# Filter-transform prologue of the second-layer Winograd convolution: column loads, staging buffers and overlap with the first image

A Trainium2 kernel in raw Bass, reviewed for correctness before it was run.

## The reference

~~~python
import numpy as np
import jax
import jax.numpy as jnp
def _softmax(x, axis=-1):
    return jax.nn.softmax(x, axis=axis)
def _gelu(x):
    return jax.nn.gelu(x, approximate=True)
def _silu(x):
    return jax.nn.silu(x)
def _sigmoid(x):
    return jax.nn.sigmoid(x)
def _layernorm(x, axis=-1, eps=1e-5):
    m = jnp.mean(x, axis=axis, keepdims=True)
    v = jnp.var(x, axis=axis, keepdims=True)
    return (x - m) / jnp.sqrt(v + eps)
def _scatter_add(tgt, idx, src, axis=0):
    return tgt.at[idx].add(src)
def _segment_sum(src, seg, n):
    return jax.ops.segment_sum(src, seg, n)
kernel_name = 'mk_conv_preact_d2_conv_nchw512_f38dea'
def setup_inputs(seed: int = 0):
    np.random.seed(seed)
    _w = jnp.asarray
    def _rec_inputs():
        import jax
        import jax.numpy as jnp
        _gk = jax.random.key(seed)
        x = -0.0002928 + 1 * jax.random.normal(jax.random.fold_in(_gk, 1), (8, 512, 32, 32), jnp.float32)
        return x
    x = _rec_inputs()
    def _L0_conv_setup():
        import jax, jax.numpy as jnp
        import numpy as np
        NUM_HEADS = 8
        key = jax.random.key(seed)
        ks = jax.random.split(key, 7)
        C = 512
        x = jax.random.normal(ks[0], (8, C, 32, 32), dtype=jnp.float32)
        s = 1.0 / np.sqrt(C)
        Wq = jax.random.normal(ks[1], (C, C), dtype=jnp.float32) * s
        bq = jax.random.normal(ks[2], (C,), dtype=jnp.float32) * 0.02
        Wk = jax.random.normal(ks[3], (C, C), dtype=jnp.float32) * s
        bk = jax.random.normal(ks[4], (C,), dtype=jnp.float32) * 0.02
        Wv = jax.random.normal(ks[5], (C, C), dtype=jnp.float32) * s
        bv = jax.random.normal(ks[6], (C,), dtype=jnp.float32) * 0.02
        return {'x': x, 'Wq': Wq, 'bq': bq, 'Wk': Wk, 'bk': bk, 'Wv': Wv, 'bv': bv}
    _L0_conv_all = _L0_conv_setup()
    _L0_conv_in = {k: v for k, v in _L0_conv_all.items() if k in ('Wq', 'bq', 'Wk', 'bk', 'Wv', 'bv', )}
    del _L0_conv_all
    def _L1_conv_setup():
        import jax, jax.numpy as jnp
        import numpy as np
        from jax import lax
        def _get_mu(x):
            bs, depth, h, w = x.shape
            ix = jnp.arange(1, h + 1, dtype=x.dtype).reshape(1, 1, h, 1)
            iy = jnp.arange(1, w + 1, dtype=x.dtype).reshape(1, 1, 1, w)
            sumX = jnp.maximum(x.sum((2, 3)), 1e-09)
            mu_x = jnp.maximum(jnp.round((ix * x).sum((2, 3)) / sumX), 1.0)
            mu_y = jnp.maximum(jnp.round((iy * x).sum((2, 3)) / sumX), 1.0)
            lin = jnp.linspace(-1.0, 1.0, h, dtype=x.dtype)
            mu_xg = lin[(mu_x - 1.0).astype(jnp.int32)]
            mu_yg = lin[(mu_y - 1.0).astype(jnp.int32)]
            return (mu_xg, mu_yg)
        def _get_mask(x, mask_weight, filt):
            bs, depth, h, w = x.shape
            mu_x, mu_y = _get_mu(x)
            posX = jnp.linspace(-1.0, 1.0, h, dtype=x.dtype).reshape(1, 1, h, 1)
            posY = jnp.linspace(-1.0, 1.0, w, dtype=x.dtype).reshape(1, 1, 1, w)
            m = jnp.abs(posX - mu_x[:, :, None, None]) + jnp.abs(posY - mu_y[:, :, None, None])
            m = 1.0 - m * mask_weight.reshape(1, depth, 1, 1)
            m = jnp.maximum(m, -1.0)
            m = jnp.where(filt.reshape(1, depth, 1, 1) == 1.0, m, 1.0)
            return m
        key = jax.random.key(seed)
        k1, k2, k3, k4 = jax.random.split(key, 4)
        bs, depth, h, w = (32, 512, 28, 28)
        out_c, kh, kw = (512, 3, 3)
        x = jax.random.uniform(k1, (bs, depth, h, w), dtype=jnp.float32)
        weight = jax.random.normal(k2, (out_c, depth, kh, kw), dtype=jnp.float32) * 0.02
        bias = jax.random.normal(k3, (out_c,), dtype=jnp.float32) * 0.02
        mask_weight = jax.random.uniform(k4, (depth,), dtype=jnp.float32)
        filt = jnp.ones((depth, 1), dtype=jnp.float32)
        return {'x': x, 'weight': weight, 'bias': bias, 'mask_weight': mask_weight, 'filter': filt, 'padding': 1}
    _L1_conv_all = _L1_conv_setup()
    _L1_conv_in = {k: v for k, v in _L1_conv_all.items() if k in ('weight', 'bias', 'mask_weight', 'filter', )}
    del _L1_conv_all
    return {
        "x": x,
        "L0_conv_Wq": _L0_conv_in["Wq"],
        "L0_conv_bq": _L0_conv_in["bq"],
        "L0_conv_Wk": _L0_conv_in["Wk"],
        "L0_conv_bk": _L0_conv_in["bk"],
        "L0_conv_Wv": _L0_conv_in["Wv"],
        "L0_conv_bv": _L0_conv_in["bv"],
        "L1_conv_weight": _L1_conv_in["weight"],
        "L1_conv_bias": _L1_conv_in["bias"],
        "L1_conv_mask_weight": _L1_conv_in["mask_weight"],
        "L1_conv_filter": _L1_conv_in["filter"],
    }
def reference(x, L0_conv_Wq, L0_conv_bq, L0_conv_Wk, L0_conv_bk, L0_conv_Wv, L0_conv_bv, L1_conv_weight, L1_conv_bias, L1_conv_mask_weight, L1_conv_filter):
    import jax
    import jax.numpy as jnp
    def _L0_conv_ref(x, Wq, bq, Wk, bk, Wv, bv):
        import jax, jax.numpy as jnp
        import numpy as np
        NUM_HEADS = 8
        B, C, W, H = x.shape
        hd = C // NUM_HEADS
        S = W * H
        t = x.reshape(B, C, S).transpose(0, 2, 1)
        q = t @ Wq.T + bq
        k = t @ Wk.T + bk
        v = t @ Wv.T + bv
        q = q.reshape(B * NUM_HEADS, S, hd)
        k = k.reshape(B * NUM_HEADS, S, hd)
        v = v.reshape(B * NUM_HEADS, S, hd)
        scores = jnp.einsum('gqd,gkd->gqk', q, k) / jnp.sqrt(jnp.asarray(hd, x.dtype))
        attn = jax.nn.softmax(scores, axis=-1)
        wv = jnp.einsum('gqk,gkd->gqd', attn, v)
        wv = wv.reshape(B, S, NUM_HEADS, hd).transpose(0, 2, 3, 1)
        return wv.reshape(B, C, W, H)
    def _L1_conv_ref(x, weight, bias, mask_weight, filter, padding):
        import jax, jax.numpy as jnp
        import numpy as np
        from jax import lax
        def _get_mu(x):
            bs, depth, h, w = x.shape
            ix = jnp.arange(1, h + 1, dtype=x.dtype).reshape(1, 1, h, 1)
            iy = jnp.arange(1, w + 1, dtype=x.dtype).reshape(1, 1, 1, w)
            sumX = jnp.maximum(x.sum((2, 3)), 1e-09)
            mu_x = jnp.maximum(jnp.round((ix * x).sum((2, 3)) / sumX), 1.0)
            mu_y = jnp.maximum(jnp.round((iy * x).sum((2, 3)) / sumX), 1.0)
            lin = jnp.linspace(-1.0, 1.0, h, dtype=x.dtype)
            mu_xg = lin[(mu_x - 1.0).astype(jnp.int32)]
            mu_yg = lin[(mu_y - 1.0).astype(jnp.int32)]
            return (mu_xg, mu_yg)
        def _get_mask(x, mask_weight, filt):
            bs, depth, h, w = x.shape
            mu_x, mu_y = _get_mu(x)
            posX = jnp.linspace(-1.0, 1.0, h, dtype=x.dtype).reshape(1, 1, h, 1)
            posY = jnp.linspace(-1.0, 1.0, w, dtype=x.dtype).reshape(1, 1, 1, w)
            m = jnp.abs(posX - mu_x[:, :, None, None]) + jnp.abs(posY - mu_y[:, :, None, None])
            m = 1.0 - m * mask_weight.reshape(1, depth, 1, 1)
            m = jnp.maximum(m, -1.0)
            m = jnp.where(filt.reshape(1, depth, 1, 1) == 1.0, m, 1.0)
            return m
        mask = _get_mask(x, mask_weight, filter)
        x_relu = jnp.maximum(x * mask, 0.0)
        out = lax.conv_general_dilated(x_relu, weight, window_strides=(1, 1), padding=[(padding, padding), (padding, padding)], dimension_numbers=('NCHW', 'OIHW', 'NCHW'))
        return out + bias.reshape(1, -1, 1, 1)
    def _gn(v, G=32, eps=1e-5):
        B_, C_, H_, W_ = v.shape
        g = v.reshape(B_, G, C_ // G, H_, W_)
        m = jnp.mean(g, axis=(2, 3, 4), keepdims=True)
        s = jnp.var(g, axis=(2, 3, 4), keepdims=True)
        return ((g - m) / jnp.sqrt(s + eps)).reshape(v.shape)
    def _ln_c(v, eps=1e-6):
        m = jnp.mean(v, axis=1, keepdims=True)
        s = jnp.var(v, axis=1, keepdims=True)
        return (v - m) / jnp.sqrt(s + eps)
    def _ln_t(v, eps=1e-5):
        m = jnp.mean(v, axis=-1, keepdims=True)
        s = jnp.var(v, axis=-1, keepdims=True)
        return (v - m) / jnp.sqrt(s + eps)
    def _to_tokens(v):
        B_, C_, H_, W_ = v.shape
        return v.reshape(B_, C_, H_ * W_).transpose(0, 2, 1)
    def _from_tokens(t, like):
        B_, C_, H_, W_ = like.shape
        return t.transpose(0, 2, 1).reshape(B_, C_, H_, W_)
    x = x + _L0_conv_ref(_gn(x), L0_conv_Wq, L0_conv_bq, L0_conv_Wk, L0_conv_bk, L0_conv_Wv, L0_conv_bv)
    x = x + _L1_conv_ref(_gn(x), L1_conv_weight, L1_conv_bias, L1_conv_mask_weight, L1_conv_filter, 1)
    return x
_drawn_inputs = setup_inputs
def setup_inputs(seed=0):
    import zlib
    import numpy as np
    out = dict(_drawn_inputs(seed))
    spreads = {'L1_conv_filter': (1.0, 0.2)}
    factors = {'L0_conv_bq': 50.886, 'L0_conv_bk': 38.867, 'L0_conv_bv': 8.0, 'L1_conv_bias': 3.924}
    for name, (base, spread) in spreads.items():
        noise = np.random.default_rng([zlib.crc32(name.encode()), seed]).standard_normal(out[name].shape)
        drawn = base * np.exp(spread * noise) if base else spread * noise
        out[name] = jnp.asarray(drawn.astype(out[name].dtype))
    for name, factor in factors.items():
        out[name] = (out[name] * factor).astype(out[name].dtype)
    return out
~~~

## The kernel before

This version passed the check below.

Parts that the change does not touch are left out, as marked.

~~~python
from contextlib import ExitStack
import concourse.bass as bass
from concourse import mybir
F32 = mybir.dt.float32
F16 = mybir.dt.float16
I32 = mybir.dt.int32
ALU = mybir.AluOpType
ACT = mybir.ActivationFunctionType
AX = mybir.AxisListType
P = 128
B, C, HW = 8, 512, 32
S = HW * HW
NC = C // P
HALF = 512
TOK = 128
D = 64
SEG = C // D
HPI = S // TOK
HPH = HALF // TOK
GRP = 16
WSCALE = 256.0
EPS = 1e-5
ROUND = 12582912.0
MAGIC = float(0x5F3759DF)
UNITS = SEG
MAX_QUOTA = [2, 2, 3, 3, 3, 2, 1, 0]
C_ID, C_GRP, C_ONE, C_IOTA, C_POS, C_END = 0, 128, 256, 320, 352, 384
B_Q, B_K, B_CONV, B_MASKW, B_FILT = 0, 4, 8, 12, 16
# ... lines 29 to 50 left out
def build(nc, x, wqT, wkT, wvT, chan, bv, wc, const, out):
    x_img = x.rearrange("b (c p) s -> b p c s", p=P)
    out_img = out.rearrange("b (c p) s -> b p c s", p=P)
    x1 = nc.dram_tensor("x1_scratch", (B, C, S), F32, kind="Internal").ap()
    wc_img = wc.rearrange("k (c p) n -> k p c n", p=P)
    recip_row = nc.dram_tensor("recip_scratch", (2, 512), F32, kind="Internal").ap()
    x1_img = x1.rearrange("b (c p) s -> b p c s", p=P)
    top = ExitStack()
    with top:
        def sem(name):
            return top.enter_context(nc.semaphore(name))
        def sb(stack, name, shape, dt):
            return stack.enter_context(nc.sbuf_tensor(name, shape, dt))
# ... lines 64 to 83 left out
        bank = [top.enter_context(nc.psum_tensor(f"bank{k}", [P, 512], F32)) for k in range(8)]
# ... lines 85 to 138 left out
        STAT_STEPS = 2 * NC + NC + 3 + 3 + 12 + 1
        STAT_AGG = 3 * NC
        STAT_DEV = STAT_AGG + 3
# ... lines 142 to 174 left out
        PER_RING = HPI * (16 + 1 + 1) + 2 * HPH + 2
        def tokens(s):
            return s // HPH, slice((s % HPH) * TOK, (s % HPH + 1) * TOK)
        st1.close()
        st2 = top.enter_context(ExitStack())
        PW = HW + 2
        PAIR = HW // 2
        u_hi = sb(st2, "u_hi", [P, 4, 3, NC, C], F16)
        u_lo = sb(st2, "u_lo", [P, 4, 3, NC, C], F16)
        v_hi = sb(st2, "v_hi", [P, 4, NC, PW, PAIR], F16)
        v_lo = sb(st2, "v_lo", [P, 4, NC, PW, PAIR], F16)
        xo = [xs[:], w_mem[:, 0:2].rearrange("p a (b n) -> p (a b) n", n=S)]
        xo_pair = [v.rearrange("p c (n two) -> p c n two", two=2) for v in xo]
        r_pad = pad_mem[:, 0:NC * PW * PW].rearrange("p (c h w) -> p c h w", c=NC, w=PW)
        rows, cols, wrow, wcol = (tab_mem[:, k] for k in range(4))
        v32_v = mix_mem[:].rearrange("p (c h w) -> p c h w", c=NC, w=PAIR)
        mask_v = mix_mem[:, 0:2 * S].rearrange("p (a h w) -> p a h w", a=2, w=HW)
        g0 = [w_mem[:, ky].rearrange("p (c n) -> p c n", n=C) for ky in range(3)]
        tail = NC * PW * PAIR * 4 - 2 * NC * C
        g1, g2 = (v[:].rearrange("p a c h w -> p (a c h w)")[:, tail:].bitcast(F32)
                  .rearrange("p (c n) -> p c n", n=C) for v in (v_lo, v_hi))
        s2 = {n: sem(n) for n in (
            "g0_loaded0", "g0_loaded1", "g0_loaded2", "g1_loaded", "g2_loaded", "g_summed", "g_mixed", "u_cast", "u_split", "pad_clear", "x_in0", "x_in1",
            "sum2_full", "sum2_free", "mask_step", "tables", "r_normed", "bias_in", "mask_out", "mask_used",
            "relu_done", "v_made", "v_cast", "v_split", "conv_full", "conv_free", "y_stored0", "y_stored1")}
        MASK_STEPS = 2 * NC + 3 + 3 + 1 + 2 + 3 + 6 + 1
        V_OF = ((0, 2, ALU.subtract), (1, 3, ALU.subtract), (1, 2, ALU.add), (2, 1, ALU.subtract))
        Y_OF = (((0, 1),), ((1, -1),), ((0, 1), (1, 1)), ((0, 1), (1, -1)))
        GROUPS = 4 * NC
        READS = tuple(len(y) for y in Y_OF)
        IMG_READS = NC * sum(READS)
        def reads_to(pos, co):
            if pos < 0:
                return co + 1
            return 4 + NC * sum(READS[:pos]) + READS[pos] * (co + 1)
        block = top.enter_context(nc.Block())
        @block.sync
        def _(sp):
            sp.dma_start(cst[:], const).then_inc(s_const, 16)
            sp.dma_start(prm[:], chan).then_inc(s_const, 16)
            sp.dma_start(bv_row[:], bv.partition_broadcast(P)).then_inc(s_const, 16)
            sp.dma_start(xs[:], x_img[0]).then_inc(s1["x_loaded"], 16)
            for n, (k, w) in enumerate(((1, wkT), (0, wqT), (2, wvT))):
                if n == 2:
# ... lines 219 to 221 left out
            def move_qk(which, t, half, first=False):
                sp.wait_ge(s1["qk_split"], 2 + 8 * t + 4 * (which + 1))
                if not first:
                    sp.sem_inc(s_passed, 1)
                    sp.wait_ge(s1["exp_done"], 4 + 64 * (t - 1))
                hi_to = ((k_a, 0), (k_b, 0)) if which == 0 else ((q_a, 0), (q_a, D))
                lo_to = (k_a, D) if which == 0 else (q_b, 0)
                for e in range(2):
                    src = slice(e * D, (e + 1) * D)
# ... lines 231 to 249 left out
            def store_x1(t, img, half):
                sp.wait_ge(s1["resid_done"], 1 + 4 * (t + 1))
                sp.sem_inc(s_passed, 1)
                sp.dma_start(x1_img[img][:, :, half * HALF:(half + 1) * HALF], xr[:, half]).then_inc(s1["x1_stored"], 16)
            def slot(img, s, prev=True, nxt=True, more=True):
                t = img * 2 + s // HPH
                r = s % HPH
                if s == 1:
                    sp.wait_ge(s1["xn_hi"], 8 * (img + 1))
                    sp.dma_start(xs[:], x_img[img + 1] if more else x1_img[0]).then_inc(s1["x_loaded"], 16)
                if s == 5 and not more:
                    sp.wait_ge(s1["value_out"], B * HPI)
                    for ky in range(3):
                        sp.dma_start(g0[ky], wc_img[3 * ky]).then_inc(s2[f"g0_loaded{ky}"], 16)
                if r == 1 and (s < HPH or more):
                    move_qk(0, t + 1, 1 - s // HPH)
                if r == 2 and (s < HPH or more):
                    move_qk(1, t + 1, 1 - s // HPH)
                if r == 1 and (s < HPH or more):
                    sp.wait_ge(s1["x1_stored"], 16 + 16 * t)
                    if s < HPH:
                        src = x_img[img][:, :, HALF:S]
                    else:
                        src = x_img[img + 1][:, :, 0:HALF]
                    sp.dma_start(xr[:, 1 - s // HPH], src).then_inc(s1[f"xr_loaded{1 - s // HPH}"], 16)
# ... lines 275 to 278 left out
                if r == 0 and prev:
                    if s == 0:
                        store_x1(t - 1, img - 1, 1)
                    else:
                        store_x1(t - 1, img, 0)
            sp.sem_inc(s1["x1_stored"], 16)
            sp.wait_ge(s1["kb_clear"], 6)
            move_qk(0, 0, 0, first=True)
            move_qk(1, 0, 0, first=True)
            send_shift(0, 0)
            slot(0, 0, prev=False)
            with sp.Fori(0, B - 1) as i:
                for s in range(1, HPI):
                    slot(i, s)
                slot(i + 1, 0)
            for s in range(1, HPI):
                slot(B - 1, s, nxt=s < HPI - 1, more=False)
            send_sums(B * HPI - 1)
            sp.dma_start(g2, wc_img[2]).then_inc(s2["g2_loaded"], 16)
            store_x1(2 * B - 1, B - 1, 1)
            sp.wait_ge(s1["x1_stored"], 16 + 16 * 2 * B)
            sp.dma_start(g1, wc_img[1]).then_inc(s2["g1_loaded"], 16)
            for ky in range(1, 3):
                sp.wait_ge(s2["u_split"], 3 * ky + 2)
                sp.dma_start(g2, wc_img[3 * ky + 2]).then_inc(s2["g2_loaded"], 16)
                sp.wait_ge(s2["g_mixed"], 2 * ky)
                sp.dma_start(g1, wc_img[3 * ky + 1]).then_inc(s2["g1_loaded"], 16)
            sp.wait_ge(s2["u_split"], 12)
            sp.dma_start(xo[1], x1_img[1]).then_inc(s2["x_in1"], 16)
            def store_image(img, b, load):
                for co in range(NC):
                    sp.wait_ge(s2["conv_free"], IMG_READS * img + reads_to(3, co))
                    sp.dma_start(out_img[img][:, co], xo[b][:, co]).then_inc(s2[f"y_stored{b}"], 16)
                if load is not None:
                    sp.wait_ge(s2[f"y_stored{b}"], 16 * NC * load)
                    sp.dma_start(xo[b], x1_img[img + 2]).then_inc(s2[f"x_in{b}"], 16)
            with sp.Fori(0, B // 2 - 1) as j:
                for b in range(2):
                    store_image(j * 2 + b, b, j + 1)
            for b in range(2):
                store_image(B - 2 + b, b, None)
            for b in range(2):
                sp.wait_ge(s2[f"y_stored{b}"], 16 * NC * (B // 2))
        @block.tensor
        def _(pe):
            ring = Count(PER_RING)
            def take():
                pe.wait_ge(s1["ring_free"], ring.value() + 1)
                dst = v_ring[ring.n % 2]
                ring.n += 1
                return dst
            def stat_item(img, k):
                dst = take()
                pe.wait_ge(s_stat, img * STAT_STEPS + (STAT_AGG, STAT_DEV)[k])
                statistics_sum(pe, dst, k).then_inc(s1["ring_full"], 1)
            def project_qk(t, half, which, j, first=False):
# ... lines 335 to 337 left out
                if first:
                    dst = (qk_bank, pv_bank)[j % 2]
                    if which + j > 0:
                        pe.wait_ge(s1["qk_out"], 4 * which + j)
                else:
                    pe.wait_ge(s1["qk_out"], 8 * t + 4 * which + j + 1)
                steps = [(a, b, c) for c in range(NC) for a, b in
# ... lines 345 to 358 left out
            def max_tile(s, m):
                half, tok = tokens(s)
                dst = take()
                pe.matmul(dst[:].rearrange("p (k t) -> p k t", t=TOK), q_a[:, half, m // 2, tok],
                          k_a[:, half, 4 * (m % 2):4 * (m % 2) + 4, tok],
                          start=True, stop=True).then_inc(s1["ring_full"], 1)
            def shift_item(h):
                dst = take()
                pe.wait_ge(s1["min_done"], h + 1)
                pe.matmul(dst[0:SEG, 0:TOK], nmin[:], ident, start=True, stop=True).then_inc(s1["ring_full"], 1)
            def den_item(h, par):
                dst = take()
                pe.wait_ge(s1["sum0"], 7 + 7 * (h + 1))
                pe.matmul(dst[0:D, :], ones, psum_acc[:, par, 0], start=True, stop=True)
                pe.wait_ge(s1["sum1"], 7 + 7 * (h + 1))
                pe.matmul(dst[D:P, :], ones, psum_acc[:, par, 1], start=True, stop=True).then_inc(s1["ring_full"], 1)
            def scores(h, s, u, part):
                half, tok = tokens(s)
# ... lines 377 to 385 left out
            def weigh(h, s, kc):
# ... lines 387 to 389 left out
                for e in range(2):
                    pe.wait_ge(s1["exp_done"], 4 + 16 * h + 2 * kc + e + 1)
                    pe.matmul(pv_bank[e * D:(e + 1) * D, :], val[:, s // HPH, s % HPH, kc * D:(kc + 1) * D],
                              prob[:, (2 * kc + e) % 8], start=(kc == 0),
                              stop=(kc == SEG - 1)).then_inc(s1["pv_done"], 1)
            def slot(img, s, prev=True, nxt=True, more=True):
                h = img * HPI + s
                t = img * 2 + s // HPH
# ... lines 398 to 431 left out
            pe.sem_inc(s1["pv_done"], 8)
            pe.sem_inc(s2["conv_full"], GROUPS)
            pe.wait_ge(s_const, 48)
            stat_item(0, 0)
            stat_item(0, 1)
            for which in range(2):
                pe.wait_ge(s1["w_split"], which + 1)
                for j in range(NC):
                    project_qk(0, 0, which, j, first=True)
            pe.wait_ge(s1["w_split"], 3)
            for g in range(HPH):
# ... lines 443 to 447 left out
            slot(0, 0, prev=False)
            with pe.Fori(0, B - 1) as i:
                ring.loop(i)
                for s in range(1, HPI):
                    slot(i, s)
                slot(i + 1, 0)
            ring.done(B - 1)
            for s in range(1, HPI):
                slot(B - 1, s, nxt=s < HPI - 1, more=False)
            weigh(B * HPI - 1, HPI - 1, SEG - 1)
            den_item(B * HPI - 1, 1)
            pe.wait_ge(s1["pv_out"], B * HPI + 1)
            def stat2(img, k):
                pe.wait_ge(s2["sum2_free"], (img - 1) * 2 + k + 1)
                pe.wait_ge(s_stat, STAT_STEPS * B + img * STAT_STEPS + (STAT_AGG, STAT_DEV)[k])
                statistics_sum(pe, qk_bank, k).then_inc(s2["sum2_full"], 1)
            def convolve(img, more=True):
                for pos in range(4):
                    pe.wait_ge(s2["u_split"], (3, 10, 12, 12)[pos])
                    pe.wait_ge(s2["v_split"], img * 4 + pos + 2)
                    for co in range(NC):
                        pe.wait_ge(s2["conv_free"], IMG_READS * img + reads_to(pos - 1, co))
                        steps = [(ky, c, u, v) for ky in range(3) for c in range(NC) for u, v in
                                 ((u_hi, v_hi), (u_hi, v_lo), (u_lo, v_hi))]
                        for n, (ky, c, u, v) in enumerate(steps):
                            mm = pe.matmul(bank[co][:].rearrange("p (h w) -> p h w", w=PAIR),
                                           u[:, pos, ky, c, co * P:(co + 1) * P],
                                           v[:, pos, c, ky:ky + HW, :],
                                           start=(n == 0), stop=(n == len(steps) - 1))
                        mm.then_inc(s2["conv_full"], 1)
                        if more and pos * NC + co in (3, 4):
                            stat2(img + 1, pos * NC + co - 3)
            with pe.Fori(0, B - 1) as i:
                convolve(i)
            convolve(B - 1, more=False)
        @block.scalar
        def _(act):
            def normed(img, half, c, first=False):
                k = 4 * half + c
                act.wait_ge(s_stat, (img + 1) * STAT_STEPS)
                dst = xn32
                if first:
                    dst = psum_acc[:, c // 2, c % 2]
                    if half == 1:
                        act.wait_ge(s1["xn_split"], k - 1)
                else:
                    act.wait_ge(s1["xn_split"], img * 8 + k + 2)
                act.activation(dst, xs[:, c, half * HALF:(half + 1) * HALF], ACT.Identity,
# ... lines 496 to 498 left out
            def qk_evacuate(t, which, j, first=False):
                act.wait_ge(s1["qk_ready"], 8 * t + 4 * which + j + 1)
                act.wait_ge(s1["qk_split"], 8 * t + 4 * which + j + 1)
                col = (B_K, B_Q)[which] + j
                src = pv_bank if first and j % 2 else qk_bank
                act.activation(qk32[:, j % 2], src[:], ACT.Identity, bias=prm[:, col:col + 1],
                               scale=1.0 / WSCALE).then_inc(s1["qk_full"], 1)
# ... lines 506 to 509 left out
            def exp_tile(h, u, e):
                act.wait_ge(s1["scores_full"], 16 * h + 2 * u + e + 1)
                act.wait_ge(s1["pv_done"], 16 * h + 2 * u + e + 1)
                act.wait_ge(s1[f"sum{e}"], 7 * h + (u + 4 if u < 4 else 7 + max(u - 4, 1)))
                act.activation(prob[:, (2 * u + e) % 8], sc_bank[(2 * u + e) % 4][:], ACT.Exp,
                               scale=float(D) ** -0.5).then_inc(s1["exp_done"], 1)
            def evacuate_pv(h):
                act.wait_ge(s1["pv_done"], 8 + 16 * (h + 1))
                act.wait_ge(s1["o_done"], h + 1)
                act.activation(pv_sb[:], pv_bank[:], ACT.Copy).then_inc(s1["pv_out"], 1)
            def norm_chunk(img, b, c):
                act.activation(r_pad[:, c, 1:HW + 1, 1:HW + 1], xo[b][:, c].rearrange("p (h w) -> p h w", w=HW),
                               ACT.Identity, bias=nbias[:, c:c + 1], scale=rstd[:, c:c + 1])\
                    .then_inc(s2["r_normed"], 1)
# ... lines 524 to 527 left out
            def relu(img, c):
                act.wait_ge(s2["mask_used"], 4 * img + c + 1)
                act.activation(r_pad[:, c, 1:HW + 1, 1:HW + 1], r_pad[:, c, 1:HW + 1, 1:HW + 1], ACT.Relu)\
                    .then_inc(s2["relu_done"], 1)
            def cast_v(img, pos):
                act.wait_ge(s2["v_made"], 4 * img + pos + 2)
                act.wait_ge(s2["conv_full"], GROUPS * img + NC * (pos + 1))
                act.activation(v_hi[:, pos], v32_v, ACT.Copy).then_inc(s2["v_cast"], 1)
            def slot(img, s, prev=True, more=True):
                h = img * HPI + s
                t = img * 2 + s // HPH
                r = s % HPH
                for u in range(UNITS):
# ... lines 541 to 550 left out
                    if s == 4 and not more and u < 4:
                        if u == 0:
                            act.wait_ge(s_stat, STAT_STEPS * (B + 1))
                            act.wait_ge(s2["pad_clear"], 1)
                        norm_chunk(0, 0, u)
                    if s == 4 and not more and u >= 4:
# ... lines 557 to 563 left out
            for c in range(NC):
                normed(0, 0, c, first=True)
            for which in range(2):
                for j in range(NC):
                    qk_evacuate(0, which, j, first=True)
            for c in range(NC):
                normed(0, 1, c, first=True)
            slot(0, 0, prev=False)
            with act.Fori(0, B - 1) as i:
                for s in range(1, HPI):
                    slot(i, s)
                slot(i + 1, 0)
            for s in range(1, HPI):
                slot(B - 1, s, more=False)
            evacuate_pv(B * HPI - 1)
            def cast_filters(pos, ky):
                if pos == 0:
                    act.wait_ge(s2[f"g0_loaded{ky}"], 16)
                elif pos == 1:
                    act.wait_ge(s2["g2_loaded"], 16 * (ky + 1))
                else:
                    act.wait_ge(s2["g_mixed"], 2 * ky + (2 if pos == 2 else 1))
                act.activation(u_hi[:, pos, ky], g2 if pos % 2 else g0[ky], ACT.Copy,
                               scale=WSCALE if pos < 2 else WSCALE / 2).then_inc(s2["u_cast"], 1)
            def prepare(img, b):
                act.wait_ge(s_stat, STAT_STEPS * B + (img + 1) * STAT_STEPS)
                act.wait_ge(s2["v_made"], 4 * img + 1)
                for c in range(NC):
                    norm_chunk(img, b, c)
                for c in range(NC):
                    bias_chunk(img, b, c)
                for c in range(NC):
                    relu(img, c)
                for pos in range(3):
                    cast_v(img, pos)
            act.wait_ge(s1["sum1"], 7 + 7 * B * HPI)
            act.wait_ge(s1["den_out"], B * HPI)
            for ky in range(3):
                cast_filters(0, ky)
            cast_v(0, 0)
            for ky in range(3):
                cast_filters(1, ky)
                if ky == 1:
                    cast_v(0, 1)
                cast_filters(3, ky)
                cast_filters(2, ky)
            act.wait_ge(s2["u_split"], 12)
            act.sem_inc(s_passed, 1)
            cast_v(0, 2)
            with act.Fori(0, B // 2 - 1) as j:
                for b in range(2):
                    cast_v(j * 2 + b, 3)
                    prepare(j * 2 + b + 1, 1 - b)
            cast_v(B - 2, 3)
            prepare(B - 1, 1)
            cast_v(B - 1, 3)
        @block.gpsimd
        def _(pool):
            def add_tile(h, s, kc):
                pool.wait_ge(s1["exp_done"], 4 + 16 * h + 2 * kc + 2)
                acc = psum_acc[:, s % 2, 1]
                pool.wait_ge(s1["sum1"], 7 + 7 * h + kc - 1)
                in0 = prob[:, 1] if kc == 1 else acc
                nc.gpsimd.tensor_tensor(acc, in0, prob[:, (2 * kc + 1) % 8], ALU.add).then_inc(s1["sum1"], 1)
            def divide(h):
                pool.wait_ge(s1["pv_out"], 1 + h + 1)
                pool.wait_ge(s1["recip_in"], 32 * (h + 1))
                nc.gpsimd.tensor_tensor(den_sb[:], pv_sb[:], den_sb[:], ALU.mult).then_inc(s1["o_done"], 1)
            def residual(h, s):
                half, tok = tokens(s)
                pool.wait_ge(s1["o_done"], 1 + h + 1)
                o_v = den_sb[:].rearrange("p (j t) -> p j t", t=TOK)
                nc.gpsimd.tensor_tensor(xr[:, half, :, tok], xr[:, half, :, tok], o_v, ALU.add)\
                    .then_inc(s1["resid_done"], 1)
            def mask_chunk(img, c):
                if c == 0:
                    pool.wait_ge(s2["tables"], img + 1)
                    pool.wait_ge(s2["v_split"], 4 * img + 1)
                if c >= 2:
                    pool.wait_ge(s2["mask_used"], 4 * img + c - 1)
                nc.gpsimd.tensor_tensor(mask_v[:, c % 2], wrow[:, c].unsqueeze(2).broadcast_to([P, HW, HW]),
                                        wcol[:, c].unsqueeze(1).broadcast_to([P, HW, HW]), ALU.subtract)\
                    .then_inc(s2["mask_out"], 1)
            def slot(img, s, prev=True, more=True):
                h = img * HPI + s
                for u in range(UNITS):
                    if s == 3 and u == 4 and not more:
                        pool.wait_ge(s1["qk_moved"], 192 * 2 * B)
                        nc.gpsimd.memset(pad_mem[:], 0.0).then_inc(s2["pad_clear"], 1)
                    if s == 7 and 1 <= u < 5 and not more:
                        mask_chunk(0, u - 1)
                    if u == 0 and prev:
                        add_tile(h - 1, (s - 1) % HPI, SEG - 1)
# ... lines 657 to 660 left out
                    if u == 7 and prev:
                        if s % HPH == 1:
                            pool.wait_ge(s1[f"xr_loaded{s // HPH}"], 16 * (img + 1))
                        residual(h - 1, (s - 1) % HPI)
            nc.gpsimd.memset(k_b[D:P], 0.0).then_inc(s1["kb_clear"], 1)
            nc.gpsimd.memset(q_b[D:P], 0.0).then_inc(s1["kb_clear"], 1)
            pool.wait_ge(s1["kb_clear"], 2)
            nc.gpsimd.memset(k_b[D:D + 1], 8.0).then_inc(s1["kb_clear"], 4)
            pool.sem_inc(s1["sum1"], 7)
            pool.sem_inc(s1["resid_done"], 1)
            slot(0, 0, prev=False)
            with pool.Fori(0, B - 1) as i:
                for s in range(1, HPI):
                    slot(i, s)
                slot(i + 1, 0)
            for s in range(1, HPI):
                slot(B - 1, s, more=False)
            add_tile(B * HPI - 1, HPI - 1, SEG - 1)
            divide(B * HPI - 1)
            residual(B * HPI - 1, HPI - 1)
            for ky in range(3):
                pool.wait_ge(s2["g_summed"], ky + 1)
                pool.wait_ge(s2["g1_loaded"], 16 * (ky + 1))
                pool.wait_ge(s2["u_split"], 3 + 3 * ky + 1)
                nc.gpsimd.tensor_tensor(g2, g0[ky], g1, ALU.subtract).then_inc(s2["g_mixed"], 1)
                pool.wait_ge(s2["g_mixed"], 2 * ky + 1)
                nc.gpsimd.tensor_tensor(g0[ky], g0[ky], g1, ALU.add).then_inc(s2["g_mixed"], 1)
            with pool.Fori(1, B) as i:
                for c in range(NC):
                    mask_chunk(i, c)
        @block.vector
        def _(dve):
            ring = Count(PER_RING)
            step = Count(STAT_STEPS)
            def item():
                dve.wait_ge(s1["ring_full"], ring.value() + 1)
                src = v_ring[ring.n % 2]
                ring.n += 1
                return src
            moments, aggregate, centre, finish = statistics(dve, xs, step)
            def split_norm(img, half, c, first=False):
                src = psum_acc[:, c // 2, c % 2] if first else xn32
                k = 4 * half + c
                dve.wait_ge(s1["xn_ready"], img * 8 + k + 1)
                dve.wait_ge(s1["xn_hi"], img * 8 + k + 1)
                dve.tensor_tensor(xn_lo[:, half, c], src, xn_hi[:, half, c], ALU.subtract)\
                    .then_inc(s1["xn_split"], 1)
            def split_qk(t, which, j):
                n = 8 * t + 4 * which + j
                dve.wait_ge(s1["qk_full"], n + 1)
                dve.wait_ge(s1["qk_out"], 1 + n + 1)
                dve.tensor_tensor(qk_lo[:, which, j], qk32[:, j % 2], qk_hi[:, which, j], ALU.subtract)\
                    .then_inc(s1["qk_split"], 1)
            def add_tile(h, s, kc):
                dve.wait_ge(s1["exp_done"], 4 + 16 * h + 2 * kc + 1)
                acc = psum_acc[:, s % 2, 0]
                dve.wait_ge(s1["sum0"], 7 + 7 * h + kc - 1)
                in0 = prob[:, 0] if kc == 1 else acc
                dve.tensor_tensor(acc, in0, prob[:, (2 * kc) % 8], ALU.add).then_inc(s1["sum0"], 1)
            def max_item(h, m):
                src = item()
                if m == 0:
                    dve.wait_ge(s1["min_done"], h)
                dve.tensor_reduce(nmax[:, m // 2, m % 2:m % 2 + 1], src[:], AX.X, ALU.max, negate=True)\
                    .then_inc(s1["ring_free"], 1)
                if m == 15:
# ... lines 727 to 736 left out
            def value_item(h, half, g):
                src = item()
                dve.scalar_tensor_tensor(out=val[:, half, g], in0=src[:], scalar=1.0 / WSCALE, in1=bv_row[:],
                                         op0=ALU.mult, op1=ALU.add).then_inc(s1["value_out"], 1)
                dve.wait_ge(s1["value_out"], h + 1)
                dve.sem_inc(s1["ring_free"], 1)
# ... lines 743 to 766 left out
            def over_hw(v):
                return v.unsqueeze(2).broadcast_to([P, NC, HW])
            def sums(img, c):
                if c == 0:
                    dve.wait_ge(s2["r_normed"], 4 * img + 4)
# ... lines 772 to 774 left out
                chain(dve.tensor_reduce(cols[:, c], v.rearrange("p h w -> p w h"), AX.X, ALU.add))
            def make_tables():
                sync()
                chain(dve.tensor_tensor(wrow, rows, iota, ALU.mult))
# ... lines 779 to 809 left out
                dve.sem_inc(s2["tables"], 1)
            def mask_chunk(img, c):
                dve.wait_ge(s2["mask_out"], 4 * img + c + 1)
                v = r_pad[:, c, 1:HW + 1, 1:HW + 1]
                dve.scalar_tensor_tensor(out=v, in0=mask_v[:, c % 2], scalar=-1.0, in1=v,
                                         op0=ALU.max, op1=ALU.mult).then_inc(s2["mask_used"], 1)
            def make_v(img, pos):
                if pos == 0:
                    dve.wait_ge(s2["relu_done"], 4 * img + 4)
# ... lines 819 to 821 left out
                dve.tensor_tensor(v32_v, d[a], d[b], op).then_inc(s2["v_made"], 1)
            def slot(img, s, prev=True, nxt=True, more=True):
                h = img * HPI + s
                t = img * 2 + s // HPH
# ... lines 826 to 894 left out
            for n, k in enumerate((1, 0, 2)):
# ... lines 896 to 900 left out
                dve.scalar_tensor_tensor(out=lo, in0=src, scalar=WSCALE, in1=hi,
                                         op0=ALU.mult, op1=ALU.subtract).then_inc(s1["w_split"], 1)
                if n == 0:
                    for c in range(NC):
                        split_norm(0, 0, c, first=True)
                if n == 1:
                    split_qk(0, 0, 0)
            for n in range(1, 2 * NC):
                split_qk(0, n // NC, n % NC)
            for g in range(HPH):
                split_norm(0, 1, g, first=True)
                value_item(g, 0, g)
            for m in range(16):
                max_item(0, m)
            shift_item(0, 0)
            slot(0, 0, prev=False)
            with dve.Fori(0, B - 1) as i:
                ring.loop(i)
                step.loop(i)
                for s in range(1, HPI):
                    slot(i, s)
                slot(i + 1, 0)
            ring.done(B - 1)
            step.done(B - 1)
            for s in range(1, HPI):
                slot(B - 1, s, nxt=s < HPI - 1, more=False)
            add_tile(B * HPI - 1, HPI - 1, SEG - 1)
            den_item(B * HPI - 1)
            invert_sums(B * HPI - 1)
            step.per = 2 * STAT_STEPS
            mstep.per = 2 * MASK_STEPS
            def split_filters(pos, ky, k):
                dve.wait_ge(s2["u_cast"], k + 1)
                dve.scalar_tensor_tensor(out=u_lo[:, pos, ky], in0=g2 if pos % 2 else g0[ky],
                                         scalar=WSCALE if pos < 2 else WSCALE / 2,
                                         in1=u_hi[:, pos, ky], op0=ALU.mult, op1=ALU.subtract)\
                    .then_inc(s2["u_split"], 1)
            def moments2(img, b, loads):
                dve.wait_ge(s2[f"x_in{b}"], 16 * loads)
                moments, aggregate, _, _ = statistics(dve, xo[b], step)
                for c in range(NC):
                    moments(c)
                aggregate()
            def group_sum(img, k):
                dve.wait_ge(s2["sum2_full"], (img - 1) * 2 + k + 1)
                (centre, finish)[k](qk_bank)
                dve.wait_ge(s_stat, step.value())
                dve.sem_inc(s2["sum2_free"], 1)
            def split_v(img, pos):
                dve.wait_ge(s2["v_cast"], 4 * img + pos + 1)
                dve.tensor_tensor(v_lo[:, pos], v32_v, v_hi[:, pos], ALU.subtract).then_inc(s2["v_split"], 1)
            def add_group(img, b, n):
                pos, co = n // NC, n % NC
                dve.wait_ge(s2["conv_full"], GROUPS * (img + 1) + n + 1)
                if pos == 0 and co == 0:
                    dve.wait_ge(s2["bias_in"], 4 * img + 4)
                dve.wait_ge(s2["conv_free"], IMG_READS * img + reads_to(pos - 1, co))
                for odd, factor in Y_OF[pos]:
                    y = xo_pair[b][:, co, :, odd]
                    dve.scalar_tensor_tensor(out=y, in0=bank[co][:], scalar=factor / WSCALE, in1=y,
                                             op0=ALU.mult, op1=ALU.add).then_inc(s2["conv_free"], 1)
            def image(img, b, loads=None):
                make_v(img, 3)
                add_group(img, b, 0)
                split_v(img, 3)
                for n in range(1, GROUPS):
                    add_group(img, b, n)
                    if loads is None:
                        continue
                    if n == 1:
                        moments2(img + 1, 1 - b, loads)
                    if n == 3:
                        group_sum(img + 1, 0)
                    if n == 4:
                        group_sum(img + 1, 1)
                    if n == 5:
                        for c in range(NC):
                            sums(img + 1, c)
                    if n == 6:
                        make_tables()
                    if 7 <= n < 9:
                        mask_chunk(img + 1, 2 * n - 14)
                        mask_chunk(img + 1, 2 * n - 13)
                    if n >= 11 and n < 14:
                        split_v(img + 1, n - 11)
                    if n >= 10 and n < 13:
                        make_v(img + 1, n - 10)
            dve.wait_ge(s1["sum1"], 7 + 7 * B * HPI)
            for ky in range(3):
                split_filters(0, ky, ky)
            split_v(0, 0)
            for ky in range(3):
                dve.wait_ge(s2["g2_loaded"], 16 * (ky + 1))
                dve.tensor_tensor(g0[ky], g0[ky], g2, ALU.add).then_inc(s2["g_summed"], 1)
                split_filters(1, ky, 3 + 3 * ky)
                if ky == 0:
                    make_v(0, 1)
                if ky == 1:
                    split_v(0, 1)
                split_filters(3, ky, 4 + 3 * ky)
                split_filters(2, ky, 5 + 3 * ky)
            make_v(0, 2)
            split_v(0, 2)
            with dve.Fori(0, B // 2 - 1) as j:
                step.loop(j)
                mstep.loop(j)
                image(j * 2, 0, j + 1)
                image(j * 2 + 1, 1, j + 1)
            step.done(B // 2 - 1)
            mstep.done(B // 2 - 1)
            image(B - 2, 0, B // 2)
            image(B - 1, 1)
_INS = ["x", "wqT", "wkT", "wvT", "chan", "bv", "wc", "const"]
def constants(np):
    c = np.zeros((P, C_END), np.float32)
    c[:, C_ID:C_ID + P] = np.eye(P)
    c[:, C_GRP:C_GRP + P] = np.kron(np.eye(P // GRP), np.full((GRP, GRP), 1.0 / GRP))
    c[:, C_ONE:C_ONE + D] = 1.0
    c[:, C_IOTA:C_IOTA + HW] = np.arange(1, HW + 1)
    c[:, C_POS:C_POS + HW] = np.linspace(-1.0, 1.0, HW)
    return c
def kernel(**inputs):
    import numpy as np
    import concourse.bacc as bacc
    from concourse.bass_utils import run_bass_kernel_spmd
    a = {k: np.asarray(v) for k, v in inputs.items()}
# ... lines 1027 to 1040 left out
    args = [nc.dram_tensor(k, arrays[k].shape, mybir.dt.from_np(arrays[k].dtype), kind="ExternalInput").ap()
            for k in _INS]
    out = nc.dram_tensor("out", (B, C, S), F32, kind="ExternalOutput").ap()
    build(nc, *args, out)
    r = run_bass_kernel_spmd(nc, [arrays], core_ids=[0])
    return r.results[0]["out"].reshape(B, C, HW, HW)
~~~

## The change

The change lets TensorE begin position 1 of the first image's convolution earlier. All three column-2 filters are loaded and split first, and only then are the column-1 filters brought in to form positions 3 and 2. Two staging buffers, `g12[0]` and `g12[1]`, alternate by `ky`; VectorE forms the difference, GpSimd forms the sum, and both are interleaved with `add_group` of image 0. Image 0 is therefore peeled out of the loops of TensorE, ScalarE and VectorE, with its own schedule for preparing image 1.

~~~diff
--- before.py
+++ after.py
@@ -190,17 +190,20 @@
         v32_v = mix_mem[:].rearrange("p (c h w) -> p c h w", c=NC, w=PAIR)
         mask_v = mix_mem[:, 0:2 * S].rearrange("p (a h w) -> p a h w", a=2, w=HW)
         g0 = [w_mem[:, ky].rearrange("p (c n) -> p c n", n=C) for ky in range(3)]
         tail = NC * PW * PAIR * 4 - 2 * NC * C
-        g1, g2 = (v[:].rearrange("p a c h w -> p (a c h w)")[:, tail:].bitcast(F32)
-                  .rearrange("p (c n) -> p c n", n=C) for v in (v_lo, v_hi))
+        g12 = [v[:].rearrange("p a c h w -> p (a c h w)")[:, tail:].bitcast(F32)
+               .rearrange("p (c n) -> p c n", n=C) for v in (v_hi, v_lo)]
+        def filter_at(pos, ky):
+            return (g0[ky], g12[ky % 2], g0[ky], g12[(ky + 1) % 2])[pos]
         s2 = {n: sem(n) for n in (
-            "g0_loaded0", "g0_loaded1", "g0_loaded2", "g1_loaded", "g2_loaded", "g_summed", "g_mixed", "u_cast", "u_split", "pad_clear", "x_in0", "x_in1",
+            "g0_loaded0", "g0_loaded1", "g0_loaded2", "g12_loaded0", "g12_loaded1", "g_summed", "g_less", "g_mixed", "u_cast", "u_split", "pad_clear", "x_in0", "x_in1",
             "sum2_full", "sum2_free", "mask_step", "tables", "r_normed", "bias_in", "mask_out", "mask_used",
             "relu_done", "v_made", "v_cast", "v_split", "conv_full", "conv_free", "y_stored0", "y_stored1")}
         MASK_STEPS = 2 * NC + 3 + 3 + 1 + 2 + 3 + 6 + 1
         V_OF = ((0, 2, ALU.subtract), (1, 3, ALU.subtract), (1, 2, ALU.add), (2, 1, ALU.subtract))
         Y_OF = (((0, 1),), ((1, -1),), ((0, 1), (1, 1)), ((0, 1), (1, -1)))
+        FIRST_STATS = 6
         GROUPS = 4 * NC
         READS = tuple(len(y) for y in Y_OF)
         IMG_READS = NC * sum(READS)
         def reads_to(pos, co):
@@ -293,19 +296,25 @@
                 slot(i + 1, 0)
             for s in range(1, HPI):
                 slot(B - 1, s, nxt=s < HPI - 1, more=False)
             send_sums(B * HPI - 1)
-            sp.dma_start(g2, wc_img[2]).then_inc(s2["g2_loaded"], 16)
+            def load_column(kx, ky):
+                sp.dma_start(g12[ky % 2], wc_img[3 * ky + kx]).then_inc(s2[f"g12_loaded{ky % 2}"], 16)
+            load_column(2, 0)
             store_x1(2 * B - 1, B - 1, 1)
             sp.wait_ge(s1["x1_stored"], 16 + 16 * 2 * B)
-            sp.dma_start(g1, wc_img[1]).then_inc(s2["g1_loaded"], 16)
+            load_column(2, 1)
+            sp.wait_ge(s2["u_split"], 4)
+            sp.wait_ge(s2["g_summed"], 1)
+            load_column(2, 2)
+            sp.wait_ge(s2["u_split"], 6)
+            load_column(1, 0)
             for ky in range(1, 3):
-                sp.wait_ge(s2["u_split"], 3 * ky + 2)
-                sp.dma_start(g2, wc_img[3 * ky + 2]).then_inc(s2["g2_loaded"], 16)
-                sp.wait_ge(s2["g_mixed"], 2 * ky)
-                sp.dma_start(g1, wc_img[3 * ky + 1]).then_inc(s2["g1_loaded"], 16)
-            sp.wait_ge(s2["u_split"], 12)
-            sp.dma_start(xo[1], x1_img[1]).then_inc(s2["x_in1"], 16)
+                sp.wait_ge(s2["u_split"], 6 + 2 * ky - 1)
+                load_column(1, ky)
+                if ky == 2:
+                    sp.wait_ge(s2["u_split"], 10)
+                    sp.dma_start(xo[1], x1_img[1]).then_inc(s2["x_in1"], 16)
             def store_image(img, b, load):
                 for co in range(NC):
                     sp.wait_ge(s2["conv_free"], IMG_READS * img + reads_to(3, co))
                     sp.dma_start(out_img[img][:, co], xo[b][:, co]).then_inc(s2[f"y_stored{b}"], 16)
@@ -460,11 +469,11 @@
             def stat2(img, k):
                 pe.wait_ge(s2["sum2_free"], (img - 1) * 2 + k + 1)
                 pe.wait_ge(s_stat, STAT_STEPS * B + img * STAT_STEPS + (STAT_AGG, STAT_DEV)[k])
                 statistics_sum(pe, qk_bank, k).then_inc(s2["sum2_full"], 1)
-            def convolve(img, more=True):
+            def convolve(img, more=True, stats=3):
                 for pos in range(4):
-                    pe.wait_ge(s2["u_split"], (3, 10, 12, 12)[pos])
+                    pe.wait_ge(s2["u_split"], (3, 6, 12, 12)[pos])
                     pe.wait_ge(s2["v_split"], img * 4 + pos + 2)
                     for co in range(NC):
                         pe.wait_ge(s2["conv_free"], IMG_READS * img + reads_to(pos - 1, co))
                         steps = [(ky, c, u, v) for ky in range(3) for c in range(NC) for u, v in
@@ -474,11 +483,12 @@
                                            u[:, pos, ky, c, co * P:(co + 1) * P],
                                            v[:, pos, c, ky:ky + HW, :],
                                            start=(n == 0), stop=(n == len(steps) - 1))
                         mm.then_inc(s2["conv_full"], 1)
-                        if more and pos * NC + co in (3, 4):
-                            stat2(img + 1, pos * NC + co - 3)
-            with pe.Fori(0, B - 1) as i:
+                        if more and pos * NC + co in (stats, stats + 1):
+                            stat2(img + 1, pos * NC + co - stats)
+            convolve(0, stats=FIRST_STATS)
+            with pe.Fori(1, B - 1) as i:
                 convolve(i)
             convolve(B - 1, more=False)
         @block.scalar
         def _(act):
@@ -579,12 +589,12 @@
             def cast_filters(pos, ky):
                 if pos == 0:
                     act.wait_ge(s2[f"g0_loaded{ky}"], 16)
                 elif pos == 1:
-                    act.wait_ge(s2["g2_loaded"], 16 * (ky + 1))
+                    act.wait_ge(s2[f"g12_loaded{ky % 2}"], 16 * (ky // 2 + 1))
                 else:
-                    act.wait_ge(s2["g_mixed"], 2 * ky + (2 if pos == 2 else 1))
-                act.activation(u_hi[:, pos, ky], g2 if pos % 2 else g0[ky], ACT.Copy,
+                    act.wait_ge(s2["g_mixed" if pos == 2 else "g_less"], ky + 1)
+                act.activation(u_hi[:, pos, ky], filter_at(pos, ky), ACT.Copy,
                                scale=WSCALE if pos < 2 else WSCALE / 2).then_inc(s2["u_cast"], 1)
             def prepare(img, b):
                 act.wait_ge(s_stat, STAT_STEPS * B + (img + 1) * STAT_STEPS)
                 act.wait_ge(s2["v_made"], 4 * img + 1)
@@ -602,21 +612,21 @@
                 cast_filters(0, ky)
             cast_v(0, 0)
             for ky in range(3):
                 cast_filters(1, ky)
-                if ky == 1:
-                    cast_v(0, 1)
+            cast_v(0, 1)
+            for ky in range(3):
                 cast_filters(3, ky)
                 cast_filters(2, ky)
             act.wait_ge(s2["u_split"], 12)
             act.sem_inc(s_passed, 1)
             cast_v(0, 2)
+            cast_v(0, 3)
+            prepare(1, 1)
             with act.Fori(0, B // 2 - 1) as j:
                 for b in range(2):
-                    cast_v(j * 2 + b, 3)
-                    prepare(j * 2 + b + 1, 1 - b)
-            cast_v(B - 2, 3)
-            prepare(B - 1, 1)
+                    cast_v(j * 2 + b + 1, 3)
+                    prepare(j * 2 + b + 2, b)
             cast_v(B - 1, 3)
         @block.gpsimd
         def _(pool):
             def add_tile(h, s, kc):
@@ -678,14 +688,10 @@
             add_tile(B * HPI - 1, HPI - 1, SEG - 1)
             divide(B * HPI - 1)
             residual(B * HPI - 1, HPI - 1)
             for ky in range(3):
-                pool.wait_ge(s2["g_summed"], ky + 1)
-                pool.wait_ge(s2["g1_loaded"], 16 * (ky + 1))
-                pool.wait_ge(s2["u_split"], 3 + 3 * ky + 1)
-                nc.gpsimd.tensor_tensor(g2, g0[ky], g1, ALU.subtract).then_inc(s2["g_mixed"], 1)
-                pool.wait_ge(s2["g_mixed"], 2 * ky + 1)
-                nc.gpsimd.tensor_tensor(g0[ky], g0[ky], g1, ALU.add).then_inc(s2["g_mixed"], 1)
+                pool.wait_ge(s2["g_less"], ky + 1)
+                nc.gpsimd.tensor_tensor(g0[ky], g0[ky], g12[ky % 2], ALU.add).then_inc(s2["g_mixed"], 1)
             with pool.Fori(1, B) as i:
                 for c in range(NC):
                     mask_chunk(i, c)
         @block.vector
@@ -930,9 +936,9 @@
             step.per = 2 * STAT_STEPS
             mstep.per = 2 * MASK_STEPS
             def split_filters(pos, ky, k):
                 dve.wait_ge(s2["u_cast"], k + 1)
-                dve.scalar_tensor_tensor(out=u_lo[:, pos, ky], in0=g2 if pos % 2 else g0[ky],
+                dve.scalar_tensor_tensor(out=u_lo[:, pos, ky], in0=filter_at(pos, ky),
                                          scalar=WSCALE if pos < 2 else WSCALE / 2,
                                          in1=u_hi[:, pos, ky], op0=ALU.mult, op1=ALU.subtract)\
                     .then_inc(s2["u_split"], 1)
             def moments2(img, b, loads):
@@ -989,27 +995,53 @@
             for ky in range(3):
                 split_filters(0, ky, ky)
             split_v(0, 0)
             for ky in range(3):
-                dve.wait_ge(s2["g2_loaded"], 16 * (ky + 1))
-                dve.tensor_tensor(g0[ky], g0[ky], g2, ALU.add).then_inc(s2["g_summed"], 1)
-                split_filters(1, ky, 3 + 3 * ky)
+                dve.wait_ge(s2[f"g12_loaded{ky % 2}"], 16 * (ky // 2 + 1))
+                dve.tensor_tensor(g0[ky], g0[ky], g12[ky % 2], ALU.add).then_inc(s2["g_summed"], 1)
                 if ky == 0:
                     make_v(0, 1)
-                if ky == 1:
-                    split_v(0, 1)
-                split_filters(3, ky, 4 + 3 * ky)
-                split_filters(2, ky, 5 + 3 * ky)
-            make_v(0, 2)
-            split_v(0, 2)
+                split_filters(1, ky, 3 + ky)
+            split_v(0, 1)
+            def less_column(ky):
+                dve.wait_ge(s2[f"g12_loaded{ky % 2}"], 16 * (3, 2, 4)[ky])
+                if ky > 0:
+                    dve.wait_ge(s2["g_mixed"], ky)
+                dve.tensor_tensor(filter_at(3, ky), g0[ky], g12[ky % 2], ALU.subtract).then_inc(s2["g_less"], 1)
+            for n in range(GROUPS):
+                add_group(0, 0, n)
+                if 1 <= n < 4:
+                    split_filters(3, n - 1, 4 + 2 * n)
+                    split_filters(2, n - 1, 5 + 2 * n)
+                if n < 3:
+                    less_column(n)
+                if n in (4, 6):
+                    make_v(0, 2 + (n - 4) // 2)
+                if n in (5, 7):
+                    split_v(0, 2 + (n - 5) // 2)
+                if n == 5:
+                    moments2(1, 1, 1)
+                if n in (6, 7):
+                    group_sum(1, n - 6)
+                if n == 8:
+                    for c in range(NC):
+                        sums(1, c)
+                if n == 9:
+                    make_tables()
+                if n in (10, 11):
+                    mask_chunk(1, 2 * n - 20)
+                    mask_chunk(1, 2 * n - 19)
+                if n >= 13:
+                    split_v(1, n - 13)
+                if 12 <= n < 15:
+                    make_v(1, n - 12)
             with dve.Fori(0, B // 2 - 1) as j:
                 step.loop(j)
                 mstep.loop(j)
-                image(j * 2, 0, j + 1)
                 image(j * 2 + 1, 1, j + 1)
+                image(j * 2 + 2, 0, j + 2)
             step.done(B // 2 - 1)
             mstep.done(B // 2 - 1)
-            image(B - 2, 0, B // 2)
             image(B - 1, 1)
 _INS = ["x", "wqT", "wkT", "wvT", "chan", "bv", "wc", "const"]
 def constants(np):
     c = np.zeros((P, C_END), np.float32)
~~~

## The check

The check is the build for the chip, then a run in the instruction-level simulator with its race detector on. The run must end, and the outputs must be finite and agree with the reference within bounds. The ways it can end:

A. it passes
B. a data race: two accesses to the same memory (SBUF, PSUM or DRAM) that nothing orders, a PSUM bank conflict among them
C. a semaphore race: a wait that different increments can meet, or an increment or clear that is not ordered with a wait and can change what the wait sees
D. deadlock or hang: instructions wait on each other for ever, whether the build finds the cycle, the simulator stops, or the run times out
E. NaN or inf turns up in an output or on the way
F. wrong values: finite, but they differ from the reference by more than the check allows
G. a read of memory that was never written or still holds another tile's data, or an access out of bounds
H. the build refuses the kernel: no space, an operand or instruction that the hardware rules do not allow, or a check of the builder such as low-precision accumulation
I. the chip stops the program with an error

## The review, before the run

**Staging buffers.** `tail` is 8704 − 4096 = 4608 fp16 elements and each position occupies 2176. So `g12[0]` and `g12[1]` lie in positions 2 and 3 of `v_hi` and `v_lo`, clear of positions 0 and 1, which TensorE reads meanwhile. They reuse the old `g2` and `g1` memory. The first loads stand at the same points in the SP stream, after `send_sums` and after all `x1_stored`.

`g12[0]` in order:
- Column (2,0) is read by the sum, cast 4 and split 4. The load of (2,2) waits for `u_split` 4 and `g_summed` 1.
- (2,2) is read up to split 6, and (1,0) waits for `u_split` 6.
- (1,0) is read by `less_column(0)` and by GpSimd. `less_column(1)` overwrites it after `g_mixed` 1.
- That difference is read by cast 9 and split 9, and (1,2) waits for `u_split` 9.
- (1,2) is last read before `g_mixed` 3, cast 12 and split 12. `cast_v(0, 2)` follows `act.wait_ge(s2["u_split"], 12)`.

`g12[1]` in order:
- (2,1) is read up to split 5. `less_column(0)` overwrites it after waiting for the load of (1,0), which itself waited for `u_split` 6, and cast 5 was already waited for.
- Split 7 releases it for (1,1).
- `less_column(2)` overwrites it after `g_mixed` 2.
- `split_v(0, 2)` at n = 5 waits for `cast_v(0, 2)`, so it comes after split 11.

**Load counts.** `g12_loaded0` reaches 16, 32, 48 and 64; `g12_loaded1` reaches 16 and 32. The waits `16 * (ky // 2 + 1)` and `16 * (3, 2, 4)[ky]` match. No two loads on one semaphore are in flight together.

**Cast and split order.** ScalarE casts positions 3 and 2 in pairs, giving `u_cast` 7 to 12. The split arguments `4 + 2 * n` and `5 + 2 * n` give k = 6 to 11, which match.

**`xo[1]` over `g0[0]` and `g0[1]`.** The load waits for `u_split` 10, which is `split_filters(2, 1)`. By then GpSimd's sums, the casts and both splits of those rows are done. `less_column(2)` uses only `g0[2]`.

**Progress.**
- `add_group(0, 0, 0)` needs `u_split` 3 and `v_split` 2. TensorE position 1 needs 6 and 3, both reached before the interleaved loop.
- At n = 1, split 7 precedes `less_column(1)`, whose load needs 7. At n = 2, split 9 precedes `less_column(2)`.
- TensorE blocks after group 6 for `moments2(1, 1, 1)`. That runs at n = 5 and needs no later TensorE work. After group 7 it waits for `group_sum(1, 0)`, which runs at n = 6, and then feeds `group_sum(1, 1)`.
- `make_v(0, 3)` at n = 6 gives `v_made` 5, which frees `cast_v(0, 3)` and `prepare(1, 1)`. `split_v(0, 3)` at n = 7 gives `v_split` 5 for GpSimd's mask of image 1.
- Tables come at n = 9, masks at 10 and 11, `make_v` at 12 to 14 and `split_v` at 13 to 15, in legal order over `mix_mem`.

**Peeled loops.**
- VectorE runs image 0, then 1 to 6 in three trips, then 7. `x_in0` waits are 16(j+1) and `x_in1` waits 16(j+2), ending at 64, which equals the four loads.
- TensorE's `Fori(1, B - 1)` covers 1 to 6. ScalarE prepares image 1, then 2 to 7, with parity `b` correct.
- The counters still advance by two images of steps per trip. Using them before `loop` matches the earlier phase, where `slot(0, 0)` precedes its loop.

**Numerics.** Positions 2 and 3 are still (g0+g2)±g1 at half scale. Position 1 is g2 at full scale.

**Least trusted place.** GpSimd no longer waits for `g_summed`, and SP waits only for its first increment. The sums for ky = 1 and 2 reach `less_column`, GpSimd and the (1,0) load only because a later VectorE instruction counted in `u_split` or `g_less` implies that the earlier sum completed. The convolution already relies on such in-order completion on TensorE, where 36 matmuls share one `conv_full` increment. VectorE's single queue should give the same. A stricter detector would report a race on `g0[1]` or `g12[0]`.

Chances: A 83, B 7, C 2, D 3, E 1, F 2, G 1, H 1, I 0.
Forecast: A.

## The result

The version passed the check.

## Why

The riskiest part is the pair of staging buffers. Each holds three or more filter columns or differences in turn, and every refill waits for the last reader of the previous content.

**`g12[0]`**
- It holds column (2,0), then (2,2), then (1,0), then the difference for ky = 1, then (1,2).
- The loads wait for `u_split` 4, 6 and 9. Split 9 is `split_filters(3, 1, 8)`, the last read of the ky = 1 difference.
- The overwrite by `less_column(1)` waits for GpSimd's read of (1,0): `dve.wait_ge(s2["g_mixed"], ky)`.

**`g12[1]`**
- `less_column(0)` writes over (2,1) after split 5, which had itself waited for cast 5.
- (1,1) is loaded at `u_split` 7, and `less_column(2)` waits for `g_mixed` 2.

The final reuse as `v_hi` and `v_lo` positions 2 and 3 is also ordered. ScalarE waits for `u_split` 12 before `cast_v(0, 2)`. VectorE's `split_v(0, 2)` at n = 5 waits for that cast.

**Load semaphores.** Columns (2,1) and (2,2) can be in flight together, so each buffer has its own semaphore. The totals are 64 and 32, and the factors `(3, 2, 4)[ky]` name the third load of buffer 0, the second of buffer 1 and the fourth of buffer 0. One shared semaphore would let parts of two loads meet a wait meant for one.

**Early load of `xo[1]`.** It covers `g0[0]` and `g0[1]`. Split 10 is `split_filters(2, 1, 9)`, the last read of `g0[1]`; it follows cast 10, which follows `g_mixed` 2. Loading at `u_split` 9 would overwrite `g0[1]` before split 10 was known to have read it.

**Statistics of image 1.**
- VectorE reaches `moments2(1, 1, 1)` at n = 5, after `add_group(0, 0, 5)`.
- TensorE asks for those moments only after group 6, through `convolve(0, stats=FIRST_STATS)`.
- With the default of 3, TensorE would stop after group 3 while VectorE waited at n = 4 for group 4. That is a deadlock (not run).

**Splits against differences.** In one trip, `split_filters(3, n - 1, ...)` comes before `less_column(n)`. At n = 1, split 7 lets SP load (1,1), which `less_column(1)` needs. With the two swapped, VectorE would wait for a load that waits for VectorE (not run).

**Peeled loops.** VectorE runs image 0, then three trips over 1 to 6, then 7. `moments2` waits for 16, 32 and 48 on `x_in0` and, counting the peeled image, 16 to 64 on `x_in1`. SP issues three and four such loads. ScalarE prepares image 1, then 2 to 7. TensorE runs 0, 1 to 6, 7.

**What the evidence does not settle.** For ky = 1 and 2 nothing waits for `g_summed`. The load of (1,0) over (2,2) is ordered after the ky = 2 sum only because split 6 follows that sum on VectorE. The pass fits a detector that takes a later VectorE completion to cover earlier instructions, but no run isolates this. The `Count` helper, the opening of `make_v` and the initial semaphore increments of the second phase are partly left out. That they fit is inferred from the pass and from the version before.

## On a chip

No chip run is shown. The VectorE page of the Trainium skill measures stale same-engine reads between consecutive instructions without a semaphore, and says that one intervening VectorE instruction removes them; in the code several VectorE instructions lie between each column-2 sum and the `less_column` that reads it, but only a chip run would confirm that. Whether the earlier start of position 1 saves time is not shown either.

## The review in hindsight

The forecast was right. The deciding step was to list the successive contents of `g12[0]` and `g12[1]` and pair each overwrite with a counted `u_split` or `g_mixed` value. The review then checked that VectorE's interleaved order supplies each count before the load that needs it: "At n = 1, split 7 precedes `less_column(1)`, whose load needs 7."

It also singled out an ordering with no semaphore of its own, that of the sums for ky = 1 and 2, and kept that at a low chance of B.

One gap is real but small. It argued in-order completion on VectorE from TensorE's shared `conv_full` increment, which is another engine.

It verified that group 6 works without saying that the default of 3 would deadlock, which is what the `stats` parameter is for.

## What to carry to other kernels

When staging buffers alternate, write down the contents of each in order and match every overwrite to the count that its last reader posts, on every engine that reads it. When one trip is peeled from a loop and given its own schedule, check again where each other engine waits inside that trip, because a position that was safe in the loop can close a cycle in the peeled copy. Give each buffer with a DMA in flight its own semaphore, as the Trainium skill's DMA page advises. Where a wait is dropped because a later instruction of the same engine stands in for it, name that instruction and the wait for its increment.
